# A change to a kernel

A Trainium2 kernel in raw Bass. Each change is traced through the code before it is run; then its result is given, and at the end why.

## The inputs

From the reference program:

~~~python
kernel_name = 'mk_xattn_seq_d2_seqx_r8_3dee25'
~~~

The reference program's inputs, by name, type and shape:

~~~text
x: float32 [2, 512, 128]
ctx_1024: float32 [2, 77, 128]
L0_xattn_ln1_g: float32 [128]
L0_xattn_ln1_b: float32 [128]
L0_xattn_ln2_g: float32 [128]
L0_xattn_ln2_b: float32 [128]
L0_xattn_ln3_g: float32 [128]
L0_xattn_ln3_b: float32 [128]
L0_xattn_a1_wq: float32 [128, 128]
L0_xattn_a1_wk: float32 [128, 128]
L0_xattn_a1_wv: float32 [128, 128]
L0_xattn_a1_wo: float32 [128, 128]
L0_xattn_a1_bo: float32 [128]
L0_xattn_a2_wq: float32 [128, 128]
L0_xattn_a2_wk: float32 [128, 128]
L0_xattn_a2_wv: float32 [128, 128]
L0_xattn_a2_wo: float32 [128, 128]
L0_xattn_a2_bo: float32 [128]
L0_xattn_ff_w1: float32 [128, 1024]
L0_xattn_ff_b1: float32 [1024]
L0_xattn_ff_w2: float32 [512, 128]
L0_xattn_ff_b2: float32 [128]
L0_xattn_d_q1: float32 [1]
L0_xattn_d_k1: float32 [1]
L0_xattn_d_v1: float32 [1]
L0_xattn_d_w1: float32 [1]
L0_xattn_d_q2: float32 [1]
L0_xattn_d_k2: float32 [1]
L0_xattn_d_v2: float32 [1]
L0_xattn_d_w2: float32 [1]
L1_xattn_W_qkv: float32 [128, 384]
L1_xattn_W_self_out: float32 [128, 128]
L1_xattn_W_q: float32 [128, 128]
L1_xattn_W_kv: float32 [128, 256]
L1_xattn_W_cross_out: float32 [128, 128]
L1_xattn_W1: float32 [128, 512]
L1_xattn_b1: float32 [512]
L1_xattn_W2: float32 [512, 128]
L1_xattn_b2: float32 [128]
L1_xattn_ln1_scale: float32 [128]
L1_xattn_ln1_bias: float32 [128]
L1_xattn_ln2_scale: float32 [128]
L1_xattn_ln2_bias: float32 [128]
L1_xattn_ln3_scale: float32 [128]
L1_xattn_ln3_bias: float32 [128]
~~~

## The kernel

This version passes the check below. Parts that the changes do not touch are left out, as marked.

~~~python
import struct
from contextlib import ExitStack
import concourse.bass as bass
from concourse import mybir
F32 = mybir.dt.float32
BF16 = mybir.dt.bfloat16
FP16 = mybir.dt.float16
ALU = mybir.AluOpType
ACT = mybir.ActivationFunctionType
AX = mybir.AxisListType
P = 128
B, N, M = 2, 512, 77
H, DH = 16, 8
# ... lines 14 to 16 left out
NC = F2 // P
# ... lines 18 to 20 left out
RND = 1.5 * 2.0 ** 23
H16 = 1024.0
BIG = 1.0e30
PARTS = 3
# ... lines 25 to 27 left out
G4 = 4
# ... lines 29 to 31 left out
AHEAD = 5
# ... lines 33 to 35 left out
GH = 4
# ... lines 37 to 44 left out
SQUARE = ["L0_xattn_a1_wq", "L0_xattn_a1_wk", "L0_xattn_a1_wv", "L0_xattn_a1_wo",
# ... lines 46 to 48 left out
def build(nc, ins, out):
    ctx = ExitStack()
    with ctx:
        def sb(name, shape, dt=F32):
            return ctx.enter_context(nc.sbuf_tensor(name, shape, dt))
        def sem(name):
            return ctx.enter_context(nc.semaphore(name))
# ... lines 56 to 63 left out
        ident = sb("ident", [P, P])
# ... lines 65 to 68 left out
        headmask = sb("headmask", [P, H])
# ... lines 70 to 74 left out
        rscal = sb("rscal", [P, 8])
        lgs = sb("lgs", [P, 2])
# ... lines 77 to 79 left out
        wsq = {n: sb("w_" + n, [P, P]) for n in SQUARE}
# ... lines 81 to 85 left out
        w1 = sb("w1", [P, F2])
        w2 = sb("w2", [P, NC, P])
        ctx_tok = sb("ctx_tok", [M, B, P])
        ctxT = sb("ctxT", [P, B * M])
        qt = sb("qt", [P, N])
# ... lines 91 to 107 stand in the diff
        otok = sb("otok", [P, B, N])
        oT = xhat[:].rearrange("p n d -> p (n d)")
        k2T = sb("k2T", [P, B * M], BF16)
        k2bd = sb("k2bd", [P, B, G4, M], BF16)
        v2i = sb("v2i", [M, B, P], BF16)
        kT1 = sb("kT1", [P, B * M])
        k1bd = sb("k1bd", [P, B, G4, M])
        v1x = sb("v1x", [M, B * H * VE + 32])
        xs, xp0, xp1, xn0, xn1 = (arena[:, k * H * M:(k + 1) * H * M].rearrange("p (h m) -> p h m", h=H)
# ... lines 117 to 126 left out
        qp, kp = ([t[:, (3 * w) * N // 2:(3 * w + 3) * N // 2].bitcast(BF16).rearrange("p (t n) -> p t n", t=PARTS)
                   for t in (share[:], arena[:, 0:3 * N])] for w in range(2))
# ... lines 129 to 131 left out
        nm = sb("nm", [P, B, NB * H])
        nm_r = sb("nm_r", [P, 2, NB * H])
        nmp = sb("nmp", [P, NB, PARTS, H], BF16)
        nmT = sb("nmT", [PARTS * H, N], BF16)
        pt1 = arena[:].rearrange("p (r g n) -> p r g n", r=2, g=GH)
# ... lines 137 to 142 stand in the diff
        ld = {n: sem("ld_" + n) for n in ["x0", "x1", "ln1", "rows", "scal", "w_a1", "w_ctx", "w_a2", "wo", "ctx",
                                          "bias", "ff", "l1a", "l1b"]}
        k_ident, k_head, k_rest, k_ids = (sem("k_" + n) for n in ["ident", "head", "rest", "ids"])
        consts_dve = sem("consts_dve")
        cols_ps = sem("cols_ps")
        cols_all = sem("cols_all")
        ln_chain, ln_var, ln_rstd, ln_xhat, ln_T, ln_out = (sem("ln_" + n) for n in
                                                            ["chain", "var", "rstd", "xhat", "T", "out"])
# ... lines 151 to 159 stand in the diff
        ctx_T = sem("ctx_T")
        ctx_Ts = sem("ctx_Ts")
        x_scores, x_max, x_sub, x_exp, x_chain, x_norm, x_16, x_T, x_evac, x_pv = (sem("x_" + n) for n in
            ["scores", "max", "sub", "exp", "chain", "norm", "16", "T", "evac", "pv"])
        y_scores, y_max, y_sub, y_exp, y_T, y_evac, y_pv, y_ox, y_oT, y_rec, y_norm = (sem("y_" + n) for n in
            ["scores", "max", "sub", "exp", "T", "evac", "pv", "ox", "oT", "rec", "norm"])
        f_mm, f_act, f_mul, f_out, g_mm, g_act, g_out = (sem("f_" + n) for n in
            ["mm", "act", "mul", "out", "mm1", "act1", "out1"])
        s_hi, s_r, s_mid, s_lo, s_v, s_ones, y_q, s_w = (sem("s_" + n) for n in
            ["hi", "r", "mid", "lo", "v", "ones", "yq", "w"])
        k_ones = sem("k_ones")
        k_head4 = sem("k_head4")
        s_scr, k_scr = ([sem(n + str(b)) for b in range(B)] for n in ["s_scr", "k_scr"])
        s_stk = {n + str(b): sem("s_stk_" + n + str(b)) for n in "qk" for b in range(B)}
        m_scores, m_max, m_chain, m_parts, m_T, m_Ts, m_scr, m_row = (sem("m_" + n) for n in
            ["scores", "max", "chain", "parts", "T", "Ts", "scr", "row"])
        p_scores, p_exp, p_pv, p_ox, p_T, p_rec, p_norm = (sem("p_" + n) for n in
            ["scores", "exp", "pv", "ox", "T", "rec", "norm"])
        stored = sem("stored")
# ... lines 179 to 181 left out
        def feat(b):
            return slice(N * b, N * b + N)
# ... lines 184 to 196 left out
        def _(sp):
# ... lines 198 to 200 left out
            sp.dma_start(x[:, tok(0), :], xv[:, tok(0), :]).then_inc(ld["x0"], 16)
            for r in range(2):
                row(LN_NAMES[r], r).then_inc(ld["ln1"], 16)
            sp.dma_start(x[:, tok(1), :], xv[:, tok(1), :]).then_inc(ld["x1"], 16)
            for n in ["L0_xattn_a1_wq", "L0_xattn_a1_wk", "L0_xattn_a1_wv"]:
                sp.dma_start(wsq[n][:], ins[n]).then_inc(ld["w_a1"], 16)
            sp.dma_start(ctx_tok[:], ins["ctx_1024"].rearrange("b m d -> m b d")).then_inc(ld["ctx"], 16)
            for n in ["L0_xattn_a2_wk", "L0_xattn_a2_wv"]:
                sp.dma_start(wsq[n][:], ins[n]).then_inc(ld["w_ctx"], 16)
            sp.dma_start(wkv[:], ins["L1_xattn_W_kv"]).then_inc(ld["w_ctx"], 16)
            for r in range(2, len(LN_NAMES)):
                row(LN_NAMES[r], r).then_inc(ld["rows"], 16)
            sp.dma_start(vrows[COL_B1_0:COL_B1_1, :], ins["L0_xattn_ff_b1"].rearrange("(a n) -> a n", n=P))\
                .then_inc(ld["rows"], 16)
            sp.dma_start(vrows[COL_B1_1:VROWS, :], ins["L1_xattn_b1"].rearrange("(a n) -> a n", n=P))\
                .then_inc(ld["rows"], 16)
            for n in BIASES:
                sp.dma_start(bias_bc[n][:], ins[n].partition_broadcast(P)).then_inc(ld["bias"], 16)
            for n in ["L0_xattn_a1_wo", "L0_xattn_a2_wo"]:
                sp.dma_start(wsq[n][:], ins[n]).then_inc(ld["wo"], 16)
            sp.dma_start(wsq["L0_xattn_a2_wq"][:], ins["L0_xattn_a2_wq"]).then_inc(ld["w_a2"], 16)
            sp.dma_start(ffw1[:], ins["L0_xattn_ff_w1"]).then_inc(ld["ff"], 16)
            sp.dma_start(ffw2[:], ins["L0_xattn_ff_w2"].rearrange("(c p) n -> p c n", p=P)).then_inc(ld["ff"], 16)
            sp.dma_start(wqkv[:], ins["L1_xattn_W_qkv"]).then_inc(ld["l1a"], 16)
            for n in ["L1_xattn_W_self_out", "L1_xattn_W_q", "L1_xattn_W_cross_out"]:
                sp.dma_start(wsq[n][:], ins[n]).then_inc(ld["l1a"], 16)
# ... lines 227 to 232 stand in the diff
                sp.dma_start(scr_k[b, 0:PARTS].rearrange("t p n -> p t n"), kp[b]).then_inc(k_scr[b], 16)
                sp.dma_start(scr_k[b, PARTS:].rearrange("t p n -> p t n"), kp[b][:, 0:PARTS - 1, :])\
                    .then_inc(k_scr[b], 16)
                sp.wait_ge(s_scr[b], 16)
                for u in range(PARTS):
                    at = PARTS * u * DH
                    sp.dma_start(q_st[at:at + PARTS * DH, b * H * N:(b + 1) * H * N],
                                 scr_q[b].rearrange("t (d h) n -> (t d) (h n)", d=DH)).then_inc(s_stk["q%d" % b], 16)
                sp.wait_ge(k_scr[b], 32)
                sp.wait_ge(a_pv, 2 * B * H)
                for u in range(PARTS):
                    at = PARTS * u * DH
                    sp.dma_start(k_st[at:at + PARTS * DH, b * H * N:(b + 1) * H * N],
                                 scr_k[b, u:u + PARTS].rearrange("t (d h) n -> (t d) (h n)", d=DH))\
                        .then_inc(s_stk["k%d" % b], 16)
            sp.wait_ge(k_ones, 1)
            sp.dma_start(k_st[DATA:ROWS, :].rearrange("t (h n) -> t h n", n=N),
                         ones_k[:].unsqueeze(1).to_broadcast([PARTS, B * H, N])).then_inc(s_ones, 16)
            for b in range(B):
                sp.wait_ge(m_Ts, b + 1)
                sp.dma_start(scr_m[b], nmT[:]).then_inc(m_scr, 16)
                sp.wait_ge(m_scr, 16 * (b + 1))
                sp.dma_start(q_st[DATA:ROWS, b * H * N:(b + 1) * H * N].rearrange("t (h n) -> t h n", h=H),
                             scr_m[b].rearrange("(t h) n -> t h n", t=PARTS)).then_inc(m_row, 16)
            for b in range(B):
                sp.wait_ge(res_ready, 5 * B + b + 1)
                sp.dma_start(out[b].rearrange("(n p) d -> p n d", p=P), x[:, tok(b), :]).then_inc(stored, 16)
            sp.wait_ge(stored, 16 * B)
        @block.gpsimd
        def _(pool):
            pool.memset(ident[:], 0.0).then_inc(k_ident, 1)
            pool.memset(neghalf[:], -0.5).then_inc(k_ident, 1)
            pool.memset(ones_row[:], 1.0).then_inc(k_ident, 1)
# ... lines 266 to 271 stand in the diff
                               pattern=[[-DH, H]], channel_multiplier=1).then_inc(k_head, 1)
            pool.wait_ge(k_head, 2)
            pool.affine_select(out=headmask[:], in_=headmask[:], compare_op=ALU.is_ge, fill=0.0, base=DH - 1,
                               pattern=[[DH, H]], channel_multiplier=-1).then_inc(k_head, 1)
            def rstd_of(g):
                b = g % B
                pool.wait_ge(ln_var, g + 1)
# ... lines 279 to 295 stand in the diff
            rstd_of(1)
            pool.memset(v1x[:], 1.0).then_inc(k_rest, 1)
            def l1_constants():
                pool.memset(mask_qk[:], 0.0).then_inc(k_rest, 1)
                pool.memset(mask_kq[:], 0.0).then_inc(k_rest, 1)
# ... lines 301 to 307 left out
            def block_diagonal(src, dst):
                for b in range(B):
                    pool.tensor_tensor(dst[:, b], src[:, b * M:(b + 1) * M].unsqueeze(1).to_broadcast([P, G4, M]),
                                       headmask4[:].unsqueeze(2).to_broadcast([P, G4, M]), ALU.mult).then_inc(c_bd, 1)
            for i in range(2):
                for j in range(2):
                    quantise(i, i, j)
            def quantise_heads(first, last):
                with pool.Fori(first, last) as k:
                    for r in range(2):
                        for j in range(2):
                            quantise(2 * k + r, r, j)
            quantise_heads(1, 8)
            pool.wait_ge(k_head4, 1)
            pool.wait_ge(q_int, 7)
            block_diagonal(k2T, k2bd)
# ... lines 324 to 332 stand in the diff
                if not (isinstance(v, int) and v < 2):
                    pool.wait_ge(x_16, v - 1)
                pool.nop(nofuse=True)
                pool.tensor_tensor(xnr[r], xpr[r], xrec[:, r, :].unsqueeze(2).to_broadcast([P, H, M]), ALU.mult)\
                    .then_inc(x_norm, 1)
# ... lines 338 to 340 left out
            with pool.Fori(1, NB) as k:
# ... lines 342 to 346 left out
            pool.wait_ge(q_int, 10)
            pool.tensor_copy(wqk.rearrange("p (w d h) -> p w d h", w=2, d=DH),
                             wqkv[:, 0:2 * P].rearrange("p (w h d) -> p w d h", w=2, d=DH)).then_inc(s_w, 1)
# ... lines 350 to 356 left out
        def _(act):
            for k, n in enumerate(SCALARS):
                act.dma_start(scal_row[0:1, k:k + 1], ins[n].rearrange("(a n) -> a n", a=1)).then_inc(ld["scal"], 16)
            def norm_out(g):
                s, b = g // B, g % B
                act.wait_ge(ln_T, g + 1)
                if g == 0:
                    act.wait_ge(consts_dve, 1)
                nc.scalar.activation(nT[:, feat(b)], ps[:, glue_banks(s, b)[0], :], ACT.Identity,
                                     bias=cols[:, 2 * s + 1:2 * s + 2], scale=cols[:, 2 * s:2 * s + 1])\
                    .then_inc(ln_out, 1)
            def out_T(g):
                b = g % B
                bank = glue_banks(after_attention(g), b)[0]
                act.wait_ge(o_T, g + 1)
                nc.scalar.activation(oT[:, feat(b)], ps[:, bank, :], ACT.Copy).then_inc(o_Ts, 1)
            def integers(n, dst, rows=P, width=N):
                act.wait_ge(qclip, n)
                nc.scalar.activation(dst, qt2[0:rows, 0:width], ACT.Copy, bias=-RND).then_inc(q_int, 1)
            act.wait_ge(k_ident, 4)
# ... lines 377 to 389 stand in the diff
                nc.scalar.activation(ctxT[:], ps[:, 7, 0:B * M], ACT.Copy).then_inc(ctx_Ts, 1)
            def kv1_copies():
                act.wait_ge(cols_all, 1)
                nc.scalar.activation(cols[:, 2:VROWS], ps[:, 7, 162:160 + VROWS], ACT.Copy).then_inc(c_kv1, 1)
                nc.scalar.activation(kT1[:], ps[:, 7, 0:B * M], ACT.Copy).then_inc(c_kv1, 1)
                act.wait_ge(k_rest, 1)
# ... lines 396 to 441 stand in the diff
                    act.wait_ge(x_norm, v - 1)
                nc.scalar.activation(xpr[r], xs, ACT.Exp, scale=lgs[:, 1:2]).then_inc(x_exp, 1)
            def cross_16(v, r):
                act.wait_ge(x_norm, v + 1)
                if not (isinstance(v, int) and v == 0):
                    act.wait_ge(x_T, v)
                nc.scalar.activation(x16[:], xnr[r], ACT.Copy, bias=H16).then_inc(x_16, 1)
# ... lines 449 to 467 left out
            for b in range(B):
                for c in range(NC):
# ... lines 470 to 473 left out
                    nc.scalar.activation(gact[:, c % 2, :], ps[:, 4 * b + 2 * (c % 2), :], ACT.Gelu,
                                         bias=cols[:, COL_B1_0 + NC + c:COL_B1_0 + NC + c + 1]).then_inc(f_act, 1)
                if b == 0:
                    norm_out(5)
            for b in range(B):
                norm_out(6 + b)
                for w, dst in enumerate([qp[b], kp[b]]):
                    act.wait_ge(proj_done, 8 + 3 * b + w + 1)
                    nc.scalar.activation(dst[:, 0, :], ps[:, 4 * b + 1 + w, :], ACT.Copy).then_inc(s_hi, 1)
                for w, dst in enumerate([qp[b], kp[b]]):
                    act.wait_ge(s_r, 2 * b + w + 1)
                    nc.scalar.activation(dst[:, 1, :], res[:, w, :], ACT.Copy).then_inc(s_mid, 1)
# ... lines 486 to 570 left out
            def relu(b):
                for c in range(NC):
                    act.wait_ge(g_mm, NC * b + c + 1)
                    nc.scalar.activation(gg[:, c, feat(b)], ps[:, 4 * b + c, :], ACT.Relu,
                                         bias=cols[:, COL_B1_1 + c:COL_B1_1 + c + 1]).then_inc(g_act, 1)
# ... lines 576 to 580 left out
        def _(pe):
            mm = nc.tensor.matmul
# ... lines 583 to 589 left out
            def project(b, bank, w):
                return mm(ps[:, bank, :], w, nT[:, feat(b)], start=True, stop=True)
# ... lines 592 to 596 left out
            def out_T(g):
                b = g % B
                bank = glue_banks(after_attention(g), b)[0]
# ... lines 600 to 605 left out
                for n in range(NB):
                    t = pe.transpose(ps[:, bank, n * P:(n + 1) * P], otok[:, b, n * P:(n + 1) * P], ident[:])
                t.then_inc(o_T, 1)
            def out_proj(g, w):
                b = g % B
                bank = glue_banks(after_attention(g), b)[1]
                pe.wait_ge(o_Ts, g + 1)
                for n in range(NB):
                    t = mm(ps[:, bank, n * P:(n + 1) * P], oT[:, N * b + n * P:N * b + (n + 1) * P], w,
                           start=True, stop=True)
                t.then_inc(o_wo, 1)
            pe.wait_ge(k_ident, 4)
            pe.wait_ge(ld["ln1"], 32)
            pe.transpose(ps[:, 5, 0:2], vrows[0:2, :], ident[0:2, 0:2]).then_inc(cols_ps, 1)
            norm_T(0)
            pe.wait_ge(ld["scal"], 16 * 8)
# ... lines 622 to 649 stand in the diff
                    for b in range(B):
# ... lines 651 to 657 stand in the diff
                    mm(ps[:, 7, 0:B * M], wkv[:, 0:P], ctxT[:], start=True, stop=True)
                    for b in range(B):
                        t = mm(ps[0:M, 7, 256 + b * P:256 + (b + 1) * P], ctxT[:, b * M:(b + 1) * M],
                               wkv[:, P:2 * P], start=True, stop=True)
# ... lines 662 to 686 stand in the diff
                        at = (q * NB + k) * P
                        t = pe.transpose(bank16(4 + j)[:, at:at + P], p16[:, i % 2, j, q, k * P:(k + 1) * P],
                                         ident16[:])
                t.then_inc(a_T, 1)
            def pv(u):
                i, j = u // 2, u % 2
                b, h = i // H, i % H
                pe.wait_ge(a_evac, u + 1)
                for q in range(2):
                    for k in range(NB):
                        at = (2 * j + q) * P + h * DH
                        w = (NB * b + k) * P + h * DH
# ... lines 699 to 706 stand in the diff
                project(b, glue_banks(1, b)[1], wsq["L0_xattn_a2_wq"][:]).then_inc(proj_done, 1)
            def cross_scores(v):
                if v:
                    pe.wait_ge(x_sub, v)
                for k in range(4):
                    rows = slice(32 * k, 32 * k + 32)
                    t = mm(ps[:, k, 0:GH * M], qi[rows, v * P:(v + 1) * P], k2bd[rows, v // NB], start=True, stop=True)
# ... lines 714 to 721 left out
            def cross_pv(v):
                pe.wait_ge(x_evac, v + 1)
                for h in range(H):
                    at = (v % NB) * P + h * DH
                    t = mm(ps[:, 6 + v // NB, at:at + DH], xpT[:, h * P:(h + 1) * P],
# ... lines 727 to 754 stand in the diff
                    cross_scores(0)
            out_T(1)
            pe.wait_ge(a_evac, UNITS)
            for v in range(1, B * NB + 3):
                if v == NB:
                    pe.wait_ge(q_int, 10)
                if v == 1:
                    out_proj(1, wsq["L0_xattn_a1_wo"][:])
# ... lines 763 to 817 left out
            def max_scores(i, blocks):
                for q in blocks:
                    n = (q + 1) * P
                    bank, ring = (q, NB) if i < H + AHEAD else (q % 2, 2)
# ... lines 822 to 825 left out
                    mm(ps[:, bank, q * P:n], identb[:], mask_qk[:], start=False, stop=True).then_inc(m_scores, 1)
# ... lines 827 to 832 left out
            def project_q(b):
                pe.wait_ge(ln_out, 8 + b + 1)
                project(b, glue_banks(4, b)[1], wsq["L1_xattn_W_q"][:]).then_inc(proj_done, 1)
            def scores_T(i, blocks):
                for k in blocks:
# ... lines 838 to 840 left out
                    bank, at = [(2, 0), (3, 0), (4, 0), (3, N - P)][k]
# ... lines 842 to 846 left out
            def pv1(group, blocks):
                b, r = group // GH, group % 2
                for k in blocks:
# ... lines 850 to 853 left out
                    for g in range(GH):
                        w = (NB * b + k) * H * VE + ((group % GH) * GH + g) * VE
                        t = mm(ps[32 * g:32 * g + 32, 5 + r, k * P:N], v1[:, w:w + 32],
# ... lines 857 to 860 left out
            def out_T1(group):
                pe.wait_ge(p_ox, group + 1)
                if group:
                    pe.wait_ge(p_norm, group)
                for q in range(NB):
                    t = pe.transpose(ps[:, 7, q * P:(q + 1) * P], ox[:, q * P:(q + 1) * P], ident[:])
# ... lines 867 to 873 stand in the diff
            pe.wait_ge(k_rest, 6)
            pe.wait_ge(s_stk["q0"], 16 * PARTS)
            pe.wait_ge(s_stk["k0"], 16 * PARTS)
            for i in range(H):
                max_scores(i, range(NB))
                keep_busy(FILL)
            shift_T(0)
            pe.wait_ge(s_stk["q1"], 16 * PARTS)
            pe.wait_ge(s_stk["k1"], 16 * PARTS)
# ... lines 883 to 916 left out
            def cross1_scores(v):
                if v:
                    pe.wait_ge(y_sub, v)
                for k in range(4):
                    rows = slice(32 * k, 32 * k + 32)
# ... lines 922 to 995 left out
        def _(dve):
            quantisations = [0]
            ts, tt = nc.vector.tensor_scalar, nc.vector.tensor_tensor
            sv = scal[:].rearrange("p (l k) -> p k l", l=2)
            def constants():
# ... lines 1001 to 1004 left out
                nc.vector.scalar_tensor_tensor(out=lgs[:], in0=sv[:, 0, :], scalar=SCALE, in1=sv[:, 1, :],
                                               op0=ALU.mult, op1=ALU.mult).then_inc(consts_dve, 1)
                tt(ods[:], sv[:, 2, :], sv[:, 3, :], ALU.mult).then_inc(consts_dve, 1)
                dve.wait_ge(consts_dve, 5)
            def norm_stats(g, eps):
# ... lines 1010 to 1022 left out
                ts(vareps[:, tok(b)], mv[:, tok(b), 1], eps, None, ALU.add).then_inc(ln_var, 1)
# ... lines 1024 to 1030 left out
            def quantise(src, r, rows, n):
                if quantisations[0]:
                    dve.wait_ge(qclip, quantisations[0])
                ts(qt[0:rows, 0:n], src, r, RND, ALU.mult, ALU.add).then_inc(qchain, 1)
                dve.wait_ge(qchain, quantisations[0] + 1)
                if quantisations[0]:
                    dve.wait_ge(q_int, quantisations[0])
                ts(qt2[0:rows, 0:n], qt[0:rows, 0:n], RND - 128.0, RND + 127.0, ALU.max, ALU.min).then_inc(qclip, 1)
                quantisations[0] += 1
            def residual(b, bank_view):
                return tt(x[:, tok(b), :], bank_view, x[:, tok(b), :], ALU.add).then_inc(res_ready, 1)
            def add_bias(b, name, norms, count):
                dve.wait_ge(ln_xhat, norms)
                bc = bias_bc[name][:].unsqueeze(1).to_broadcast([P, NB, P])
                tt(x[:, tok(b), :], x[:, tok(b), :], bc, ALU.add).then_inc(bias_in, 1)
                dve.wait_ge(bias_in, count)
            norm_stats(0, EPS0)
            dve.wait_ge(cols_ps, 1)
            nc.vector.tensor_copy(cols[:, 0:2], ps[:, 5, 0:2]).then_inc(consts_dve, 1)
            norm_apply(0)
# ... lines 1051 to 1079 stand in the diff
                dve.wait_ge(a_exp, 4 * i + 2 * j + 2)
                if not (isinstance(i, int) and i == 0):
                    dve.wait_ge(a_scaled, 2 * i + j - 1)
                nc.vector.reciprocal(rsum[:, j, :], psums[:, j, :]).then_inc(a_rec, 1)
            def evacuate(i, j):
                dve.wait_ge(a_T, 2 * i + j + 1)
# ... lines 1086 to 1125 stand in the diff
                    step(i)
            def output0(b, stage):
                ts(otok[:, b, :], ps[:, 6 + b, :], ods[:, stage:stage + 1], None, ALU.mult).then_inc(o_tok, 1)
# ... lines 1129 to 1151 stand in the diff
            def bc(t):
                return t[:].rearrange("p (k h) -> p k h", k=4).unsqueeze(3).to_broadcast([P, 4, 4, M])
            def shifted(v, scores_sem, max_sem, exp_sem, sub_sem):
                dve.wait_ge(scores_sem, v + 1)
                nc.vector.tensor_reduce(xmax[:].rearrange("p (k h) -> p k h", k=4), s_view, AX.X, ALU.max)\
                    .then_inc(max_sem, 1)
                dve.wait_ge(max_sem, v + 1)
                if not (isinstance(v, int) and v == 0):
                    dve.wait_ge(exp_sem, v)
                tt(heads4(xs), s_view, bc(xmax), ALU.subtract).then_inc(sub_sem, 1)
            def cross_rec(v, r):
# ... lines 1163 to 1165 left out
                ts(xtmp[:], xsum[:], scal[:, 7:8], None, ALU.mult).then_inc(x_chain, 1)
# ... lines 1167 to 1170 left out
            def cross_evac(v):
# ... lines 1172 to 1174 left out
                ts(xpT.rearrange("m (k n) -> m k n", k=2), ps[0:M, 4:6, :].bitcast(FP16), H16, 255.0,
                   ALU.subtract, ALU.min).then_inc(x_evac, 1)
# ... lines 1177 to 1181 left out
            dve.wait_ge(a_pv, 2 * B * H)
# ... lines 1183 to 1256 left out
            def shift_parts(b):
                src = nm[:, b].rearrange("p (q h) -> p q h", q=NB)
# ... lines 1259 to 1271 left out
            def group_out(group, b):
# ... lines 1273 to 1275 left out
                dst = otok[:, b, :].rearrange("p (q r) -> p q r", q=NB)
                at = (group - b * GH) * GH * DH
# ... lines 1278 to 1354 left out
~~~

## The check

Each version is built for the chip and then run in the instruction-level simulator with its race detector on. The run must end, and the outputs must be finite and agree with the reference within bounds. A version can fail by a data race, a semaphore race, a deadlock, NaN or inf, wrong values, a read of memory that it has not written, or a refusal by the build. The simulator fills memory that was never written with NaN and refuses most reads of bytes that still belong to an earlier tile.

## Change 1, to the kernel above

~~~diff
--- before.py
+++ after.py
@@ -91,17 +91,21 @@
         qt2 = sb("qt2", [P, N])
         wqk = qt2[:, 0:2 * P]
         qi = sb("qi", [P, B * N], BF16)
-        ki = sb("ki", [P, B * N], BF16)
         vi = sb("vi", [P, B * NB * P], BF16)
         q_st = sb("q_st", [ROWS, B * H * N], BF16)
         k_st = sb("k_st", [P, B * H * N], BF16)
+        q4, k4 = (k_st[:, w * B * G4 * N:(w + 1) * B * G4 * N].rearrange("p (b t n) -> p b t n", b=B, t=G4)
+                  for w in range(2))
+        kparts = k_st[:, 2 * B * G4 * N:2 * B * G4 * N + B * PARTS * N].rearrange("p (b t n) -> p b t n", b=B, t=PARTS)
+        place_q = sb("place_q", [32, P], BF16)
+        place_k = sb("place_k", [32, P + PARTS * DH], BF16)
         arena = sb("arena", [P, 2 * GH * HW])
-        pexp = arena[:, 0:4 * N].rearrange("p (j q n) -> p j q n", j=2, q=2)
+        pexp = arena[:, 0:8 * N].rearrange("p (r j q n) -> p r j q n", r=2, j=2, q=2)
+        kscaled = arena[:, 8 * N:9 * N]
         psums = sb("psums", [P, 2, 2])
         rsum = sb("rsum", [P, 2, 2])
         prec = sb("prec", [P, 2, 2])
         nmax = sb("nmax", [P, 2, 2])
-        nbias = sb("nbias", [P, 2, 2])
         share = sb("share", [P, 6 * N])
         p16 = share[:, 0:4 * N].bitcast(FP16).rearrange("p (r j q n) -> p r j q n", r=2, j=2, q=2)
         pT = share[:, 4 * N:6 * N].bitcast(BF16).rearrange("p (j q k n) -> p j q k n", j=2, q=2, k=NB)
@@ -137,6 +141,7 @@
         gact = sb("gact", [P, 2, N])
         gg = arena[:, GH * HW:GH * HW + NC * B * N].rearrange("p (c n) -> p c n", c=NC)
         ps = ctx.enter_context(nc.psum_tensor("ps", [P, 8, N], F32))
+        scr_i = nc.dram_tensor("scr_i", [B, 1 + PARTS, P, N], BF16, kind="Internal").ap()
         scr_q = nc.dram_tensor("scr_q", [B, PARTS, P, N], BF16, kind="Internal").ap()
         scr_k = nc.dram_tensor("scr_k", [B, 2 * PARTS - 1, P, N], BF16, kind="Internal").ap()
         scr_m = nc.dram_tensor("scr_m", [B, PARTS * H, N], BF16, kind="Internal").ap()
@@ -151,9 +156,11 @@
         res_ready = sem("res_ready")
         proj_done = sem("proj_done")
         qchain, qclip, q_int = (sem(n) for n in ["qchain", "qclip", "q_int"])
-        a_mask, a_mask_hi, a_mask1 = sem("a_mask"), sem("a_mask_hi"), sem("a_mask1")
-        a_scores, a_max, a_bias, a_exp, a_rec, a_scaled, a_quant, a_T, a_evac, a_pv = (sem("a_" + n) for n in
-            ["scores", "max", "bias", "exp", "rec", "scaled", "quant", "T", "evac", "pv"])
+        i_hi, i_r, i_mid, i_lo, i_place, i_ps, i_q0, i_k0 = (sem("i_" + n) for n in
+            ["hi", "r", "mid", "lo", "place", "ps", "q0", "k0"])
+        i_scr, i_stk = ([sem(n + str(b)) for b in range(B)] for n in ["i_scr", "i_stk"])
+        a_scores, a_max, a_exp, a_rec, a_scaled, a_quant, a_T, a_evac, a_pv = (sem("a_" + n) for n in
+            ["scores", "max", "exp", "rec", "scaled", "quant", "T", "evac", "pv"])
         o_tok, o_T, o_Ts, o_wo = (sem("o_" + n) for n in ["tok", "T", "Ts", "wo"])
         c_ready, c_kv1, c_bd = (sem("c_" + n) for n in ["ready", "kv1", "bd"])
         bias_in = sem("bias_in")
@@ -227,6 +234,20 @@
             sp.dma_start(w1[:], ins["L1_xattn_W1"]).then_inc(ld["l1b"], 16)
             sp.dma_start(w2[:], ins["L1_xattn_W2"].rearrange("(c p) n -> p c n", p=P)).then_inc(ld["l1b"], 16)
             for b in range(B):
+                first = 1 - b
+                sp.wait_ge(q_int, [2, 5][b])
+                sp.dma_start(scr_i[b, 0], qi[:, feat(b)]).then_inc(i_scr[b], 16)
+                sp.wait_ge(i_lo, b + 1)
+                sp.dma_start(scr_i[b, 1:].rearrange("t p n -> p t n"), kparts[:, b]).then_inc(i_scr[b], 16)
+                sp.wait_ge(i_scr[b], 32)
+                for g in range(G4):
+                    for p in range(PARTS):
+                        at = 32 * g + DH * p
+                        for dst, src in ((q4, 0), (k4, 1 + p)):
+                            sp.dma_start(dst[at:at + DH, b, first:, :],
+                                         scr_i[b, src].rearrange("(t g d) n -> g d t n", t=G4, g=G4)[g, :, first:, :])\
+                                .then_inc(i_stk[b], 16)
+            for b in range(B):
                 sp.wait_ge(s_lo, 2 * b + 1)
                 sp.dma_start(scr_q[b].rearrange("t p n -> p t n"), qp[b]).then_inc(s_scr[b], 16)
                 sp.wait_ge(s_lo, 2 * b + 2)
@@ -266,6 +287,16 @@
             pool.wait_ge(k_ident, 3)
             pool.affine_select(out=ident[:], in_=ident[:], compare_op=ALU.not_equal, fill=1.0, base=0,
                                pattern=[[-1, P]], channel_multiplier=1).then_inc(k_ident, 1)
+            pool.memset(place_q[:], 0.0).then_inc(i_place, 1)
+            pool.memset(place_k[:], 0.0).then_inc(i_place, 1)
+            pool.wait_ge(i_place, 2)
+            pool.wait_ge(k_ident, 4)
+            corner = ident[0:32, 0:32].rearrange("r (g d) -> r g d", g=G4)
+            for p in range(PARTS):
+                pool.tensor_copy(place_q[:].rearrange("r (g c) -> r g c", g=G4)[:, :, DH * p:DH * p + DH], corner)\
+                    .then_inc(i_place, 1)
+            pool.tensor_copy(place_k[:, PARTS * DH:].rearrange("r (g c) -> r g c", g=G4)[:, :, 0:DH], corner)\
+                .then_inc(i_place, 1)
             pool.memset(headmask[:], 1.0).then_inc(k_head, 1)
             pool.wait_ge(k_head, 1)
             pool.affine_select(out=headmask[:], in_=headmask[:], compare_op=ALU.is_ge, fill=0.0, base=0,
@@ -279,17 +310,12 @@
                 pool.tensor_tensor(rstd[:, tok(b)], vareps[:, tok(b)], neghalf[:], ALU.pow).then_inc(ln_rstd, 1)
             def quantise(i, r, j):
                 u = 2 * i + j
-                pool.wait_ge(a_rec, u + 1)
-                if not (isinstance(i, int) and i < 1):
-                    pool.wait_ge(a_quant, u - 1)
-                pool.nop(nofuse=True)
-                pool.tensor_scalar(prec[:, j, :], rsum[:, j, :], rscal[:, 3:4], None, ALU.mult).then_inc(a_scaled, 1)
                 pool.wait_ge(a_scaled, u + 1)
                 if not (isinstance(i, int) and i < 2):
                     pool.wait_ge(a_T, u - 3)
                 pool.nop(nofuse=True)
                 for q in range(2):
-                    w = pool.tensor_scalar(p16[:, r, j, q, :], pexp[:, j, q, :], prec[:, j, q:q + 1], H16,
+                    w = pool.tensor_scalar(p16[:, r, j, q, :], pexp[:, r, j, q, :], prec[:, j, q:q + 1], H16,
                                            ALU.mult, ALU.add)
                 w.then_inc(a_quant, 1)
             rstd_of(0)
@@ -324,9 +350,9 @@
             quantise_heads(8, 9)
             pool.wait_ge(c_kv1, 3)
             block_diagonal(kT1, k1bd)
-            quantise_heads(9, 11)
+            quantise_heads(9, 12)
             rstd_of(2)
-            quantise_heads(11, B * H // 2)
+            quantise_heads(12, B * H // 2)
             l1_constants()
             def normalise(v, r):
                 pool.wait_ge(x_chain, 3 * v + 3)
@@ -377,13 +403,18 @@
             nc.scalar.activation(ident16[:], ident[:], ACT.Copy).then_inc(k_ids, 1)
             nc.scalar.activation(identb[:], ident[:], ACT.Copy).then_inc(k_ids, 1)
             norm_out(0)
-            integers(1, qi[:, feat(0)])
-            integers(2, ki[:, feat(0)])
-            act.wait_ge(k_head, 3)
-            act.wait_ge(q_int, 2)
-            for h in range(2):
-                nc.scalar.activation(k_st[:, h * N:(h + 1) * N], ki[:, feat(0)], ACT.Copy,
-                                     scale=headmask[:, h:h + 1]).then_inc(a_mask, 1)
+            def key_part(n, b):
+                if n == 0:
+                    act.wait_ge(q_int, 3 * b + 1)
+                    nc.scalar.activation(kparts[:, b, 0, :], kscaled, ACT.Copy).then_inc(i_hi, 1)
+                else:
+                    act.wait_ge(i_r, b + 1)
+                    nc.scalar.activation(kparts[:, b, 1, :], kscaled, ACT.Copy).then_inc(i_mid, 1)
+            key_part(0, 0)
+            integers(2, qi[:, feat(0)])
+            key_part(1, 0)
+            act.wait_ge(i_ps, 1)
+            nc.scalar.activation(q4[:, 0, 0, :], ps[:, 4, :], ACT.Copy).then_inc(i_q0, 1)
             integers(3, vi[:, feat(0)])
             def context_copy():
                 act.wait_ge(ctx_T, 1)
@@ -396,46 +427,57 @@
                 nc.scalar.activation(v1x[:, 0:B * H * VE].rearrange("m (r e) -> m r e", e=VE)[:, :, 0:DH],
                                      ps[0:M, 7, 256:512].rearrange("m (r e) -> m r e", e=DH), ACT.Copy)\
                     .then_inc(c_kv1, 1)
-            def exps(i, j):
+            def scaled(i, j):
+                u = 2 * i + j
+                act.wait_ge(a_rec, u + 1)
+                if not (isinstance(i, int) and i < 1):
+                    act.wait_ge(a_quant, u - 1)
+                nc.scalar.activation(prec[:, j, :], rsum[:, j, :], ACT.Copy, scale=rscal[:, 3:4]).then_inc(a_scaled, 1)
+            def exps(i, r, j):
                 u = 2 * i + j
                 act.wait_ge(a_max, u + 1)
-                nc.scalar.activation(nbias[:, j, :], nmax[:, j, :], ACT.Copy, scale=lgs[:, 0:1]).then_inc(a_bias, 1)
-                act.wait_ge(a_bias, u + 1)
+                if not (isinstance(i, int) and i < 2):
+                    act.wait_ge(a_quant, u - 3)
+                for q in range(2):
+                    nc.scalar.activation(pexp[:, r, j, q, :], ps[:, 2 * j + q, :], ACT.Exp, bias=nmax[:, j, q:q + 1],
+                                         accum_out=psums[:, j, q:q + 1]).then_inc(a_exp, 1)
+            def exp_head(i, r):
+                exps(i, r, 0)
                 if not (isinstance(i, int) and i == 0):
-                    act.wait_ge(a_quant, u - 1)
-                for q in range(2):
-                    nc.scalar.activation(pexp[:, j, q, :], ps[:, 2 * j + q, :], ACT.Exp,
-                                         bias=nbias[:, j, q:q + 1], scale=lgs[:, 0:1],
-                                         accum_out=psums[:, j, q:q + 1]).then_inc(a_exp, 1)
+                    scaled(i - 1, 1)
+                exps(i, r, 1)
+                scaled(i, 0)
             def exp_scores(first, last):
-                with act.Fori(first, last) as i:
-                    for j in range(2):
-                        exps(i, j)
-            for i in range(15):
-                for j in range(2):
-                    exps(i, j)
+                with act.Fori(first, last) as k:
+                    for r in range(2):
+                        exp_head(2 * k + r, r)
+            for i in range(H):
+                exp_head(i, i % 2)
                 if i == 1:
                     norm_out(1)
                 if i == 4:
-                    integers(4, qi[:, feat(1)])
+                    key_part(0, 1)
                 if i == 6:
-                    integers(5, ki[:, feat(1)])
-                if i == 8:
+                    key_part(1, 1)
+                if i == 7:
+                    integers(5, qi[:, feat(1)])
+                if i == 9:
                     integers(6, vi[:, feat(1)])
-                if i == 9:
+                if i == 10:
                     context_copy()
-                if i == 11:
+                if i == 12:
                     integers(7, k2T[:], width=B * M)
                     integers(8, v2i[:].rearrange("m b n -> m (b n)"), rows=M, width=B * P)
-                if i == 14:
+                if i == 15:
                     kv1_copies()
-            exp_scores(15, 20)
+            exp_scores(8, 11)
             out_T(0)
-            exp_scores(20, 26)
+            exp_scores(11, 14)
             norm_out(2)
-            exp_scores(26, 28)
+            exp_scores(14, 15)
             integers(9, qi[:, feat(0)])
-            exp_scores(28, B * H)
+            exp_scores(15, 16)
+            scaled(B * H - 1, 1)
             def cross_exp(v, r):
                 act.wait_ge(x_sub, v + 1)
                 if not (isinstance(v, int) and v < 2):
@@ -622,28 +664,28 @@
             mm(ps[:, 6, 0:8], ones_row[:], scal_row[:], start=True, stop=True).then_inc(cols_ps, 1)
             pe.wait_ge(ld["w_a1"], 48)
             pe.wait_ge(ln_out, 1)
-            project(0, 1, wsq["L0_xattn_a1_wq"][:]).then_inc(proj_done, 1)
-            project(0, 2, wsq["L0_xattn_a1_wk"][:]).then_inc(proj_done, 1)
+            project(0, 1, wsq["L0_xattn_a1_wk"][:]).then_inc(proj_done, 1)
+            project(0, 2, wsq["L0_xattn_a1_wq"][:]).then_inc(proj_done, 1)
             project_tok(0, 3, wsq["L0_xattn_a1_wv"][:]).then_inc(proj_done, 1)
             def prepare(u):
                 if u == 2:
                     norm_T(1)
                 if u == 6:
                     pe.wait_ge(ln_out, 2)
-                    project(1, 7, wsq["L0_xattn_a1_wq"][:]).then_inc(proj_done, 1)
+                    project(1, 7, wsq["L0_xattn_a1_wk"][:]).then_inc(proj_done, 1)
                 if u == 10:
                     pe.wait_ge(qchain, 4)
-                    project(1, 7, wsq["L0_xattn_a1_wk"][:]).then_inc(proj_done, 1)
+                    project(1, 7, wsq["L0_xattn_a1_wq"][:]).then_inc(proj_done, 1)
                 if u == 14:
                     pe.wait_ge(qchain, 5)
                     project_tok(1, 7, wsq["L0_xattn_a1_wv"][:]).then_inc(proj_done, 1)
-                if u == 18:
+                if u == 19:
                     pe.wait_ge(qchain, 6)
                     pe.wait_ge(ld["ctx"], 16)
                     for b in range(B):
                         t = pe.transpose(ps[:, 7, M * b:M * b + M], ctx_tok[:, b, :], ident[0:M, 0:M])
                     t.then_inc(ctx_T, 1)
-                if u == 22:
+                if u == 23:
                     pe.wait_ge(ld["w_ctx"], 48)
                     pe.wait_ge(ctx_Ts, 1)
                     mm(ps[:, 7, 0:B * M], wsq["L0_xattn_a2_wk"][:], ctxT[:], start=True, stop=True)
@@ -651,7 +693,7 @@
                         t = mm(ps[0:M, 7, 256 + b * P:256 + (b + 1) * P], ctxT[:, b * M:(b + 1) * M],
                                wsq["L0_xattn_a2_wv"][:], start=True, stop=True)
                     t.then_inc(c_ready, 1)
-                if u == 27:
+                if u == 28:
                     pe.wait_ge(qchain, 8)
                     pe.wait_ge(ld["rows"], 16 * len(LN_NAMES))
                     pe.transpose(ps[:, 7, 160:160 + VROWS], vrows[:], ident[0:VROWS, 0:VROWS])
@@ -662,25 +704,25 @@
                     t.then_inc(cols_all, 1)
             def scores(u):
                 i, j = u // 2, u % 2
-                b = i // H
-                if i < 2:
-                    pe.wait_ge(a_mask, i + 1)
-                elif i < H:
-                    pe.wait_ge(a_mask_hi, i - 1)
-                else:
-                    pe.wait_ge(a_mask1, i - H + 1)
+                b, h = i // H, i % H
+                t, g = h // G4, h % G4
+                if u == 2 * G4:
+                    pe.wait_ge(i_stk[0], 2 * 16 * G4 * PARTS)
+                elif u == 2 * H:
+                    pe.wait_ge(i_stk[1], 2 * 16 * G4 * PARTS)
+                rows = slice(32 * g, 32 * g + PARTS * DH)
                 for q in range(2):
                     if u >= 2:
                         pe.wait_ge(a_exp, 2 * u + q - 3)
-                    at = b * N + (2 * j + q) * P
-                    mm(ps[:, 2 * j + q, :], qi[:, at:at + P], k_st[:, i * N:(i + 1) * N],
+                    at = (2 * j + q) * P
+                    mm(ps[:, 2 * j + q, :], q4[rows, b, t, at:at + P], k4[rows, b, t, :],
                        start=True, stop=True).then_inc(a_scores, 1)
             def transposes(u):
                 i, j = u // 2, u % 2
                 if u >= 2:
                     pe.wait_ge(a_evac, u - 1)
                 for _ in range(FILL_UNIT):
-                    mm(ps[:, 4 + j, :], ki[:, 0:P], ki[:, feat(0)], start=True, stop=True)
+                    mm(ps[:, 4 + j, :], vi[:, 0:P], vi[:, feat(0)], start=True, stop=True)
                 pe.wait_ge(a_quant, u + 1)
                 for q in range(2):
                     for k in range(NB):
@@ -699,8 +741,18 @@
                         t = mm(ps[:, 6 + b, at:at + DH], pT[:, j, q, k, :], vi[:, w:w + DH],
                                start=(k == 0), stop=(k == NB - 1))
                 t.then_inc(a_pv, 1)
+            pe.wait_ge(i_place, 6)
             pe.wait_ge(q_int, 2)
+            pe.wait_ge(consts_dve, 1)
+            mm(ps[:, 4, :], place_q[:], qi[0:32, feat(0)], start=True, stop=True).then_inc(i_ps, 1)
+            pe.wait_ge(i_lo, 1)
+            for p in range(PARTS):
+                t = mm(ps[:, 5, :], place_k[:, DH * (PARTS - p):DH * (PARTS - p) + P], kparts[0:32, 0, p, :],
+                       start=(p == 0), stop=(p == PARTS - 1))
+            t.then_inc(i_ps, 1)
             pe.wait_ge(k_ids, 2)
+            pe.wait_ge(i_q0, 1)
+            pe.wait_ge(i_k0, 1)
             def project_q0(b):
                 pe.wait_ge(ld["w_a2"], 16)
                 pe.wait_ge(ln_out, 2 + b + 1)
@@ -727,28 +779,28 @@
                            v2i[:, v // NB, h * DH:(h + 1) * DH], start=True, stop=True)
                 t.then_inc(x_pv, 1)
             UNITS = 2 * B * H
-            for u in range(UNITS + 4):
+            for u in range(UNITS + 5):
                 if u == 1:
                     pe.wait_ge(q_int, 3)
                 if u < UNITS:
                     scores(u)
-                if 3 <= u < UNITS + 3:
-                    transposes(u - 3)
-                if u == 36:
+                if 4 <= u < UNITS + 4:
+                    transposes(u - 4)
+                if u == 37:
                     pe.wait_ge(c_kv1, 3)
-                if u >= 4:
-                    pv(u - 4)
+                if u >= 5:
+                    pv(u - 5)
                 prepare(u)
-                if u == 38:
+                if u == 40:
                     pe.wait_ge(ld["wo"], 32)
                     out_T(0)
-                if u == 40:
+                if u == 45:
                     out_proj(0, wsq["L0_xattn_a1_wo"][:])
-                if u == 49:
+                if u == 52:
                     norm_T(2)
-                if u == 53:
+                if u == 58:
                     project_q0(0)
-                if u == UNITS + 2:
+                if u == UNITS + 3:
                     pe.wait_ge(a_exp, 2 * UNITS)
                     pe.wait_ge(c_bd, 2)
                     pe.wait_ge(q_int, 9)
@@ -867,7 +919,7 @@
                 t.then_inc(p_T, 1)
             def keep_busy(n):
                 for _ in range(n):
-                    mm(ps[:, 4, :], ki[:, 0:P], qi[:, feat(0)], start=True, stop=True)
+                    mm(ps[:, 4, :], vi[:, 0:P], qi[:, feat(0)], start=True, stop=True)
             keep_busy(FILL0)
             pe.wait_ge(s_v, 1)
             pe.wait_ge(s_lo, 2)
@@ -1051,29 +1103,37 @@
             norm_stats(1, EPS0)
             constants()
             norm_apply(1)
-            for k in range(3):
-                dve.wait_ge(proj_done, k + 1)
-                quantise(ps[:, 1 + k, :], rscal[:, k:k + 1], P, N)
-            def quantise_b1(k):
-                dve.wait_ge(proj_done, 3 + k + 1)
-                quantise(ps[:, 7, :], rscal[:, k:k + 1], P, N)
+            def project_quantise(n, bank, column):
+                dve.wait_ge(proj_done, n)
+                quantise(ps[:, bank, :], rscal[:, column:column + 1], P, N)
+            def key_scaled(b):
+                dve.wait_ge(qclip, 3 * b + 1)
+                if b:
+                    dve.wait_ge(i_lo, 1)
+                ts(kscaled, qt2[:], RND, lgs[:, 0:1], ALU.subtract, ALU.mult).then_inc(q_int, 1)
+            def key_rest(b):
+                dve.wait_ge(i_hi, b + 1)
+                tt(kscaled, kscaled, kparts[:, b, 0, :], ALU.subtract).then_inc(i_r, 1)
+            def key_low(b):
+                dve.wait_ge(i_mid, b + 1)
+                tt(kparts[:, b, 2, :], kscaled, kparts[:, b, 1, :], ALU.subtract).then_inc(i_lo, 1)
+            project_quantise(1, 1, 1)
+            key_scaled(0)
+            project_quantise(2, 2, 0)
+            key_rest(0)
+            project_quantise(3, 3, 2)
+            key_low(0)
+            dve.wait_ge(i_ps, 2)
+            nc.vector.tensor_copy(k4[:, 0, 0, :], ps[:, 5, :]).then_inc(i_k0, 1)
             def quantise_context():
                 dve.wait_ge(c_ready, 1)
                 quantise(ps[:, 7, 0:B * M], rscal[:, 5:6], P, B * M)
                 quantise(ps[0:M, 7, 256:512], rscal[0:M, 6:7], M, B * P)
-            def mask_k0(h):
-                ts(k_st[:, h * N:(h + 1) * N], ki[:, feat(0)], headmask[:, h:h + 1], None, ALU.mult)\
-                    .then_inc(a_mask_hi, 1)
             dve.wait_ge(k_head, 3)
-            dve.wait_ge(q_int, 2)
-            for h in range(2, 4):
-                mask_k0(h)
             nc.vector.tensor_reduce(headmask4[:], headmask[:].rearrange("p (k j) -> p j k", j=G4), AX.X, ALU.add)\
                 .then_inc(k_head4, 1)
             def row_max(i, j):
                 dve.wait_ge(a_scores, 4 * i + 2 * j + 2)
-                if not (isinstance(i, int) and i == 0):
-                    dve.wait_ge(a_bias, 2 * i + j - 1)
                 nc.vector.tensor_reduce(nmax[:, j, :], ps[:, 2 * j:2 * j + 2, :], AX.X, ALU.max, negate=True)\
                     .then_inc(a_max, 1)
             def row_rec(i, j):
@@ -1086,40 +1146,37 @@
                 if not (isinstance(i, int) and i == 0):
                     dve.wait_ge(a_pv, 2 * i + j - 1)
                 ts(pT[:, j], bank16(4 + j), H16, 255.0, ALU.subtract, ALU.min).then_inc(a_evac, 1)
-            def mask_k1(i):
-                ts(k_st[:, bass.ds((H + i) * N, N)], ki[:, feat(1)], headmask[:, bass.ds(i, 1)], None, ALU.mult)\
-                    .then_inc(a_mask1, 1)
             def step(i, full=True):
                 row_max(i, 0)
                 row_rec(i - 1, 1)
                 if full:
-                    evacuate(i - 2, 1)
+                    evacuate(i - 2, 0)
                 row_max(i, 1)
                 row_rec(i, 0)
-                evacuate(i - 1, 0)
+                if full:
+                    evacuate(i - 2, 1)
             row_max(0, 0)
             row_max(0, 1)
             row_rec(0, 0)
             for i in range(1, H):
                 step(i, i > 1)
-                if i + 3 < H:
-                    mask_k0(i + 3)
                 if i == 3:
-                    quantise_b1(0)
+                    project_quantise(4, 7, 1)
+                    key_scaled(1)
                 if i == 5:
-                    quantise_b1(1)
+                    key_rest(1)
+                if i == 6:
+                    project_quantise(5, 7, 0)
                 if i == 7:
-                    quantise_b1(2)
-                    dve.wait_ge(q_int, 5)
-                if i >= 8:
-                    mask_k1(2 * i - 16)
-                    mask_k1(2 * i - 15)
-                if i == 9:
+                    key_low(1)
+                if i == 8:
+                    project_quantise(6, 7, 2)
+                if i == 10:
                     dve.wait_ge(ld["bias"], 16 * len(BIASES))
                     add_bias(0, BIASES[0], 1, 1)
-                if i == 11:
+                if i == 12:
                     quantise_context()
-                if i == 13:
+                if i == 14:
                     add_bias(1, BIASES[0], 2, 2)
             def steps(first, last):
                 with dve.Fori(first, last) as i:
@@ -1129,23 +1186,23 @@
             def quantise_q0(b):
                 dve.wait_ge(proj_done, 6 + b + 1)
                 quantise(ps[:, glue_banks(1, b)[1], :], rscal[:, 4:5], P, N)
-            steps(H, 19)
+            steps(H, 20)
             dve.wait_ge(a_pv, 2 * H)
             output0(0, 0)
-            steps(19, 21)
+            steps(20, 24)
             dve.wait_ge(o_wo, 1)
             residual(0, ps[:, 6, :])
             norm_stats(2, EPS0)
-            steps(21, 24)
+            steps(24, 26)
             norm_apply(2)
             add_bias(0, BIASES[1], 3, 3)
-            steps(24, 28)
+            steps(26, 30)
             quantise_q0(0)
-            steps(28, B * H)
+            steps(30, B * H)
             row_rec(B * H - 1, 1)
-            evacuate(B * H - 2, 1)
-            evacuate(B * H - 1, 0)
-            evacuate(B * H - 1, 1)
+            for i in (B * H - 2, B * H - 1):
+                for j in range(2):
+                    evacuate(i, j)
             s_view = ps[:, 0:4, 0:4 * M].rearrange("p k (h m) -> p k h m", h=4)
             def heads4(t):
                 return t.rearrange("p (k h) m -> p k h m", k=4)
~~~

### Trace

1. Hunks in order.
- Allocations: `ki` and `nbias` go. `q4`, `k4` and `kparts` become views of `k_st`; `place_q` and `place_k` are new. `pexp` gains a parity index `r`, and `kscaled` takes `arena` columns 8N to 9N.
- DRAM and semaphores: `scr_i`, the `i_*` family, `i_scr`, `i_stk`; the mask semaphores and `a_bias` go.
- SP: bounce of `qi` and `kparts` through `scr_i` into `q4`/`k4`.
- Pool: placement matrices are built; the `prec` computation leaves `quantise`; `rstd_of(2)` comes later.
- ACT: `key_part`, a copy into `q4`, `scaled`, and a new order of exps and integers.
- PE: wk is projected before wq, scores use K=24 row tiles, placement matmuls use banks 4 and 5, filler reads `vi`, and the lag grows by one.
- DVE: `key_scaled`, `key_rest`, `key_low`, the `k4` copy, and new evacuation and quantise order.

2. Views. `k_st` has B*H*N = 16384 columns. `q4` takes 0..4095, `k4` 4096..8191, `kparts` 8192..11263: disjoint and inside. `arena` already holds five slices of H*M = 1232, at least 6160 columns; `kscaled` ends at 4608. SBUF shrinks: `ki` freed 2048 bytes per partition, and the placement tiles take 256 and 304.

3. Placement matrices. `place_q[r, 32g+8p+d]` = ident[r, 8g+d], so the matmul puts `qi` row 8g+d at 32g+8p+d. For `place_k`, column 24+32g+d holds the corner; the slice starts at 24-8p, so part p lands at 32g+8p+d. For p=2 the slice is 8..135 and the last used column is 127. Both zero memsets finish before the copies (`pool.wait_ge(i_place, 2)`). PE waits for 6 = 2+3+1 increments. Every read byte is written.

4. Stacking DMAs. `"(t g d) n -> g d t n"` at `[g, :, first:, :]` gives 8 rows of d and 3 or 4 values of t; head 4t+g goes to tile t, rows 32g+8p. `scores` uses t = h // G4, g = h % G4, so they agree. Batch 0 starts at t=1, since t=0 comes from the PE. Per batch 24 DMAs add 384 = 2*16*4*3, the waited full count. The DRAM read follows `sp.wait_ge(i_scr[b], 32)`, the full count of both writes. The Trainium skill (DMA page) says only the full increment means all data landed; these are full counts.

5. Can different increments satisfy a `q_int` wait, now that DVE and ACT both increment it? DVE makes it 1 in `key_scaled(0)`. ACT waits for 1 in `key_part(0, 0)`, then makes 2 and 3. Before its fourth clip DVE waits for 3, then `key_scaled(1)` makes 4. ACT's `key_part(0, 1)` waits for 4 before `integers(5)`. The chain has one order. `qt2` is also guarded: its next overwrite waits for q_int 1 or 4.

6. Key split. ACT rounds `kscaled` into part 0 (`i_hi`); DVE subtracts in place after `i_hi`; ACT rounds part 1 after `i_r`; DVE writes part 2 after `i_mid`. Batch 1 reuses `kscaled` after `i_lo` 1. Three bf16 parts cover fp32 precision. Scaling the key by `lgs[:, 0:1]` replaces scaling in Exp, and max is now taken on scaled scores, so `bias=nmax` with no scale is consistent. `lgs` was waited for inside `constants()`.

7. Startup banks. Bank 5 held `cols_ps`, read by DVE; `pe.wait_ge(consts_dve, 1)` covers that. Bank 4 is read by ACT and bank 5 by DVE; PE waits `i_q0` and `i_k0` before any score or filler. The DVE read of bank 3 precedes `i_k0`, through its qchain wait. Startup cycle: PE needs q_int 2, ACT needs i_ps 1, DVE needs i_ps 2, PE needs i_lo 1; each producer comes earlier in its own stream, so it opens.

8. Does dropping the `a_bias` wait let `row_max` overwrite `nmax` too soon? `row_max` of unit u waits for both scores of u. PE issued the second after a_exp 2u-2, which covers both exps of unit u-2, the previous readers of that j. Closed.

9. `psums`: exps(i,0) follows `scaled(i-1,0)`, which waited for that `a_rec`; exps(i,1) follows `scaled(i-1,1)`. `prec`: unit u waits a_quant u-1, so unit u-2 has been consumed. `pexp`: unit u waits a_quant u-3, so unit u-4 with the same r and j is consumed. Pool waits a_scaled u+1, which implies a_rec and a_exp. `rsum` is rewritten after a_scaled u-1. All hold.

10. Steady schedule. step(i) needs scores 2i, then transposes 2i-4 (PE turn 2i), scores 2i+1, then transposes 2i-3 (turn 2i+1). At turn 2i PE needs a_evac 2i-5 for transposes and 2i-4 for pv, both from step(i-1). For i=2: evacuate(0,0) needs transposes(0) at turn 4; turn 5 needs a_quant 2, from scaled(0,1) in exp_head(1). At the end, turn 66 needs a_evac 61, whose transpose ran at turn 64; the last four evacuations cover units 60..63 and pv(63) is turn 68, the last of UNITS+5. No cycle.

11. Side work. Turn 10 needs qchain 4, after step(3). Turn 14 needs qchain 5, after step(6), whose last need is turn 13. Turn 19 needs qchain 6, after step(8), needing turn 17. Turn 23 needs `ctx_Ts`, after exp_head(10), needing turn 21. Turn 28 needs qchain 8, after step(12), needing turn 25 and ACT's q_int 7 only for the later clip. Turn 37 needs c_kv1 3, after exp_head(15). Key waits: key_rest(1) after step(5) needs ACT past head 4; key_low(1) after step(7) needs head 6. Batch 1 stacking waits i_lo 2 and q_int 5, both long before turn 32. Each opens.

12. Later glue. out_T(0) at 40 needs step(19) and pv(31) at turn 36. ACT's out_T(0) follows head 21; out_proj at 45 follows; residual waits after step(23). rstd_of(2) sits after head 23, and step(25) needs only unit 47 transposed; `norm_stats(2)` precedes step(24). norm_T(2) at 52 follows step(25), and project_q0 at 58 follows head 27. quantise_q0 after step(29) needs turn 59. No blocking loop. Heads: 16 unrolled plus k=8..15 gives 32, then `scaled(31, 1)`.

13. PE legality. Row tiles start at 0, 32, 64, 96 with K=24, as the array's 32-row grid allows. The PSUM page warns that different row tiles must not write one bank together: two scores in one bank are separated by the a_exp wait, and both placement matmuls sit at row 0. Filler reads `vi` 0..511, written before q_int 3, waited for at turn 1; `integers(6)` writes the other half.

14. Reuse. Layer 1 writes `k_st` after `sp.wait_ge(a_pv, 2 * B * H)`, past every read of `q4`/`k4`. `qi` feat(0) is rewritten by integers(9) after scores past turn 8, hence after the bounce completed. Any use of `ki` in omitted lines cannot be checked.

15. No fault survives. The riskiest access is `row_max` rewriting `nmax` with its wait removed, closed by `pe.wait_ge(a_exp, 2 * u + q - 3)` ahead of the scores it waits for. The split-key arithmetic and the shared `q_int` chain also hold, so a pass is forecast.

Verdict before the run: it passes the check (chance of passing: 84 in 100).

### Result

The version passed the check. It also gave the right result on a Trainium2 chip.

## Why change 1 passed

A near version deadlocked:

~~~text
DeadlockException: Deadlock detected!
simulate(): machine quiescent with 42 timeline(s) still parked — deadlock:
  core 0 I-149: parked on SemWait { wait: SyncWait { sync_type: semaphore, id: 194, ant_name: Some("s_lo"), wait_mode: sem_ge_imm, wait_value: Some(1), wait_reg: None }, receive_overhead_ns: 0 }
  core 0 I-2113: parked on SemWait { wait: SyncWait { sync_type: semaphore, id: 151, ant_name: Some("a_evac"), wait_mode: sem_ge_imm, wait_value: Some(23), wait_reg: None }, receive_overhead_ns: 29 }
~~~

From that version to this one:

~~~diff
--- before.py
+++ after.py
@@ -466,5 +466,5 @@
                 if i == 10:
                     context_copy()
-                if i == 13:
+                if i == 12:
                     integers(7, k2T[:], width=B * M)
                     integers(8, v2i[:].rearrange("m b n -> m (b n)"), rows=M, width=B * P)
~~~

The place nearest to breaking is the context quantisation. DVE runs `quantise_context()` after `step(12)`. Its second `quantise` makes qchain 8, then stops at `dve.wait_ge(q_int, quantisations[0])` with the value 7. DVE cannot enter `step(13)` before ACT's `integers(7, ...)` supplies that increment.

The line that keeps it right is `if i == 12:` in ACT's loop. `exp_head(12)` needs a_max 26 and a_rec 25, both made by `step(12)`, so ACT reaches `integers(7, ...)` without anything from `step(13)`. It makes q_int 7, DVE clips, and `integers(8, ...)` follows.

In the near version the line read `if i == 13:`. ACT first had to finish `exp_head(13)`, whose `exps(13, 1, 0)` waits for a_max 27 from `row_max(13, 0)` in `step(13)`. DVE and ACT then wait for each other. `step(12)` leaves a_evac at 22, and `pv(22)` in turn 27 waits for 23: likely the parked I-2113. I-149 on `s_lo` is likely a later-stage wait starved by the same cycle. The message prints neither the DVE nor the ACT wait; that pair follows from the code.

The trace in hindsight. The forecast was right. Step 11 decides the case but leaves its main link open: it says "ACT's q_int 7 only for the later clip". That is true of `pe.wait_ge(qchain, 8)` in PE's turn 28, though `transposes(24)` in the same turn also waits for a_evac 23, which comes from `step(13)`. The same clip, however, stands ahead of `step(13)` on DVE, and the step never checks that `integers(7, ...)` comes after head 12 and not head 13. "Each opens" was therefore not earned for this wait, though it holds. Step 10's turn 66 also has `pv(61)` waiting for a_evac 62, which unit 61, transposed in turn 65, supplies. The pass settles step 14's doubt about omitted uses of `ki` as far as the build and this run go.

To carry over. When work is interleaved into two engines' unrolled loops, check each wait in both directions: if DVE waits inside its side work after step i, the ACT instruction that answers must not stand behind a head that needs step i+1.
